# Graph transformer layer with edge attention, linear attention and routed experts

A Trainium2 kernel in raw Bass, and a series of changes to it. Each change is traced through the code, then its result is given.

The kernel places the 20000 edges in rows of S = 4 slots and scatters their records to `table_d` through staging tiles on the Pool engine. For each of RT = 49 tiles it gathers one query row and four key/value rows per partition into one of KVB = 4 buffers. The vector engine forms logits, the scalar engine exponentiates them, and the value slices are weighted, slices 0 and 1 by the vector engine and 2 and 3 by the scalar engine. The tensor engine then sums the slices in a PSUM bank, and one-hot matmuls merge the tile rows into node rows of `Y`; the token mixing, an output projection and routed experts share the same residual `X`. Semaphores order the engines and the DMAs, and `Steps.link` makes the vector engine wait for the linked instruction of its own before it goes on.

## The inputs

The reference program's inputs, by name, type and shape:

~~~text
x: float32 [1250, 512]
src: int32 [20000]
dst: int32 [20000]
edge_attr_8: float32 [20000, 8]
L0_gnn_Wq: float32 [512, 512]
L0_gnn_bq: float32 [512]
L0_gnn_Wk: float32 [512, 512]
L0_gnn_bk: float32 [512]
L0_gnn_Wv: float32 [512, 512]
L0_gnn_bv: float32 [512]
L0_gnn_Wo: float32 [512, 512]
L0_gnn_bo: float32 [512]
L0_mix_w_qkv: float32 [1536, 512]
L0_mix_w_out: float32 [512, 512]
L0_mix_gamma: float32 [512]
L0_ffn_Wg: float32 [512, 8]
L0_ffn_W1: float32 [8, 512, 1024]
L0_ffn_b1: float32 [8, 1024]
L0_ffn_W2: float32 [8, 1024, 512]
L0_ffn_b2: float32 [8, 512]
~~~

## The kernel

This version passes the check below. Parts that the changes do not touch are left out, as marked.

~~~python
import numpy as np
import concourse.bass as bass
from concourse import mybir
from contextlib import ExitStack
F32, BF16, I32 = mybir.dt.float32, mybir.dt.bfloat16, mybir.dt.int32
ALU, ACT, AX = mybir.AluOpType, mybir.ActivationFunctionType, mybir.AxisListType
P = 128
N, D = 1250, 512
HEADS, DK = 8, 64
E = 20000
NT = (N + P - 1) // P
NPAD = NT * P
LAST = N - (NT - 1) * P
KC = D // P
EPS = 1e-5
EP = 125
ET = E // EP
EG = 4
GROUPS = ET // EG
TURN = 4
KVB = 4
SD = 2
SG = 10
LG = 16
S = 4
ROWS = N + E // S
RT = (ROWS + P - 1) // P
MG = (RT + 3) // 4
REC = 2 + HEADS
BIG = 1e30
NOBODY = 1e6
NONODE = 4096.0
YW = DK + 1
NE, HID = 8, 1024
HC = HID // P
TOPK = 2
XT = (TOPK * N + NE * (P - 1) + NE) // P
HH = HID // 512
NCH = [(0, 512), (512, 512), (1024, N - 1024)]
KB = 1024
class Steps:
    def __init__(self, eng, sem):
        self.eng, self.sem, self.done, self.base, self.k = eng, sem, 0, None, 0
    def link(self, ins):
        ins.then_inc(self.sem, 1)
        self.k += 1
        self.eng.wait_ge(self.sem, self.k + (self.done if self.base is None else self.base))
    def enter(self, n, per_turn):
        self.done += self.k
        self.k, self.per_turn = 0, per_turn
        self.base = n * per_turn + self.done
    def leave(self, turns):
        assert self.k == self.per_turn, self.k
        self.done += turns * self.per_turn
        self.base, self.k = None, 0
def gps_layer(nc, x, src, dst, edge_attr, Wq, bq, Wk, bk, Wv, bv, Wo, bo, w_qkv, w_out, gamma,
              Wg, W1, b1, W2, b2, out):
    ctx = ExitStack()
    with ctx:
        base = ((nc.sbuf_base + 63) // 64) * 64
        def at(name, kb, shape, dt=F32):
            return place(name, shape, dt, base + int(kb * KB))
        def place(name, shape, dt, offset):
            size = int(np.prod(shape[1:])) * mybir.dt.size(dt)
            assert offset + size <= base + 206 * KB, name
            return nc.alloc_sbuf_tensor_at(name, shape, dt, offset=offset)
        def sem(name):
            return ctx.enter_context(nc.semaphore(name))
# ... lines 69 to 89 left out
        X = at("X", 16, [P, NT, D])
        att = at("att", 90, [P, ET * HEADS])
        empty = at("empty", 104, [P, RT * S, REC])
        onehot_lo = at("onehot_lo", 100, [P, TURN, EG, P], BF16)
        before = at("before", 97, [P, 2, EG, P], BF16)
        src_i = at("src_i", 112, [P, ET], I32)
        dst_i = at("dst_i", 112.75, [P, ET], I32)
        part_i = at("part_i", 113.5, [P, ET], I32)
        lo_b = at("lo_b", 114.25, [P, ET], BF16)
        hi_b = at("hi_b", 114.625, [P, ET], BF16)
        records = at("records", 120, [P, ET, REC])
        place_i = at("place_i", 126.25, [P, ET], I32)
        stage_r = [at(f"stage_r{j}", 126.875 + 0.40625 * j, [P, SG, REC]) for j in range(2)]
        stage_i = [at(f"stage_i{j}", 127.6875 + 0.0625 * j, [P, SG], I32) for j in range(2)]
        onehot_loT = at("onehot_loT", 128, [P, ET, P], BF16)
        onehot_hi = at("onehot_hi", 168, [P, ET, NT], BF16)
        count = at("count", 172, [P, ET, NT])
        upto = at("upto", 178.5, [P, ET, NT])
        within = at("within", 185, [P, ET, NT])
        first_b = at("first_b", 191.5, [P, ET, 2, NT], BF16)
        first_f = at("first_f", 198, [P, ET, NT])
        first_i = at("first_i", 172, [P, ET, NT], I32)
        halves_i = at("halves_i", 178.5, [P, ET, NT], I32)
        found = at("found", 172, [P, LG, 2, NT])
        parts = at("parts", 174, [P, ET, 2])
# ... lines 115 to 127 left out
        XNT = at("XNT", 36, [P, KC, NPAD])
# ... lines 129 to 136 left out
        QT = at("QT", 56, [P, KC, NPAD])
        qs = [at(f"qs{j}", 76 + 2 * j, [P, D]) for j in range(2)]
        KT = at("KT", 172, [P, KC, NPAD])
        KE = at("KE", 36, [P, NT, D])
        V = at("V", 128, [P, NT, D])
# ... lines 142 to 154 left out
        qrec = at("qrec", sm + 0.625, [P, HEADS])
        table = at("table", 6, [P, RT, S, REC])
        YR = at("YR", 44, [P, RT, HEADS, YW])
        kv_at = [148, 166, 184, 16]
        KV = [at(f"KV{b}", kv_at[b], [P, S, 2 * D]) for b in range(KVB)]
        QG = [at(f"QG{b}", kv_at[b] + 16, [P, D]) for b in range(KVB)]
        logit = at("logit", 145.125, [P, KVB, S, HEADS])
        prob = at("prob", 145.625, [P, KVB, S, HEADS])
        rowmax = at("rowmax", 143.5625, [P, RT, HEADS])
        rowfloor = at("rowfloor", 146.125, [P, HEADS])
        idx = [at(f"idx{b}", 13.6875 + 0.03125 * b, [P, S + 1], I32) for b in range(KVB)]
        nodes8 = at("nodes8", 202, [P, RT, HEADS])
        LT = at("LT", 148, [HEADS, RT * P])
        seg = at("seg", 173.25, [HEADS, RT * P + 1])
        nodes_c = at("nodes_c", 198.4375, [HEADS, 4 * P + 1])
        node_off = at("node_off", 205.5, [P, RT])
        Mrow = at("Mrow", 202, [P, RT, HEADS])
        onehot_n = at("onehot_n", 148, [P, 4, 2 * P])
        Y = at("Y", 176, [P, NT + 1, HEADS, YW])
        yden = at("yden", 202, [P, NT, HEADS])
        YN = at("YN", 44, [P, NT, D])
        YT = at("YT", 64, [P, KC, NPAD])
        Wo_s = at("Wo_s", 84, [P, KC, D])
        HT = at("HT", 36, [P, KC, NPAD])
# ... lines 179 to 209 left out
        psum = ctx.enter_context(nc.psum_tensor("psum", [P, 8, 512], F32))
        bank = [psum[:, i, :] for i in range(8)]
        def bf(b):
            return bank[b][:, 0:256].bitcast(BF16)
        sent_h = nc.dram_tensor("tokens_by_expert", [XT * P, D], F32, kind="Internal").ap()
        got_y = nc.dram_tensor("expert_rows", [XT * P, D], F32, kind="Internal").ap()
        q_dram = nc.dram_tensor("q_rows", [NPAD, D], F32, kind="Internal").ap()
        x_dram = nc.dram_tensor("residual", [NPAD, D], F32, kind="Internal").ap()
        kv_dram = nc.dram_tensor("kv_rows", [NPAD, 2 * D], F32, kind="Internal").ap()
        table_d = nc.dram_tensor("sorted_edges", [RT * P * S, REC], F32, kind="Internal").ap()
        names = """consts edges_in pad_ready x_in empty_ready empty_out onehot_lo_ready loT_psum loT_ready
            same_psum before_ready counts_psum counts_ready first_ready rowcount_ready prefix_psum
            found_psum places_ready staged dve gp xn_ready tr_psum tr_done unit_psum send_ready
            kt_psum kmax_ready kt_exp ke_psum ke_done q_sub q_exp q_ready qt_psum qt_done ctx_psum
            ctx_ready m_psum m_ready mix_psum mix_copied mixvar_ready mixstd_ready var_ready
            std_ready kv_zero idx_ready pv_act logit_ready prob_ready pv_ready y_psum y_copied lt_psum
            lt_done nodes_ready seg_chunk m_back m_scan w_ready w_exp onehot_n_ready yr_scaled
            merge_psum merged yn_ready yt_psum yt_done wo_psum wo_done x_away x_back xs_ready
            lin_psum lin_done zero_ready zero_out den_ready parts_ready experts_in tokens_sent
            th_psum th_ready hid_psum hid_biased hid_ready hidT_psum hidT_ready ye_psum ye_ready
            owners_ready both_ready ranks_psum combined back_zero x_done h_ready ht_psum ht_done
            r_psum r_ready r_exp out_done records_ready act_passed pool_passed""".split()
        q = {n: sem(n) for n in names}
        scat = [sem(f"scattered{j}") for j in range(2)]
        gath = [sem(f"gathered{j}") for j in range(KVB)]
        sent = [sem(f"sent{j}") for j in range(2)]
        hrow_in = [sem(f"hrow_in{j}") for j in range(2)]
        y_out = [sem(f"y_out{j}") for j in range(2)]
        back_in = [sem(f"back_in{j}") for j in range(4)]
        wts = {n: sem("in_" + n) for n in ("wqkv", "raw", "rawo", "bias", "gamma", "table", "wo", "wg", "b1", "b2")}
        q = type("Semaphores", (), q)
        block = ctx.enter_context(nc.Block())
        def in_turns(eng, step):
            assert GROUPS == TURN * NT
            for g in range(TURN):
                step(g, 0, g, max(0, 2 - g), 0)
            with eng.Fori(1, NT - 1) as n:
                for u in range(TURN):
                    step(n * TURN + u, n, u, 0, 0)
            for g in range(GROUPS - TURN, GROUPS + 2):
                step(g, g // TURN, g % TURN, 0, max(0, 1 + g - GROUPS))
        def apart(eng):
            eng.sem_inc(q.act_passed if eng.engine == mybir.EngineType.Activation else q.pool_passed, 1)
        @block.sync
        def _(sp):
# ... lines 255 to 257 left out
            sp.wait_ge(q.pad_ready, 2)
            sp.dma_start(src_i[0:EP, :], src.rearrange("(p t) -> p t", t=ET)).then_inc(q.edges_in, 16)
            sp.dma_start(dst_i[0:EP, :], dst.rearrange("(p t) -> p t", t=ET)).then_inc(q.edges_in, 16)
            sp.dma_start(att[0:EP, :], edge_attr.rearrange("(p t) h -> p (t h)", t=ET)).then_inc(q.edges_in, 16)
            for i, w in enumerate((Wq, Wk, Wv)):
                sp.dma_start(Wqkv[:, i, :, :], w.rearrange("(k p) d -> p k d", p=P)).then_inc(wts["wqkv"], 16)
            def row(to, b, arrived):
                sp.dma_start(to[:, :], b.rearrange("(a d) -> a d", a=1).broadcast_to([P, D])).then_inc(arrived, 16)
            for t, b in ((bias_q, bq), (bias_k, bk), (bias_v, bv), (bias_o, bo)):
                row(t, b, wts["bias"])
            sp.wait_ge(q.empty_ready, 1)
            sp.dma_start(table_d.rearrange("(p r) c -> p (r c)", p=P), empty[:, :, :]).then_inc(q.empty_out, 16)
            sp.wait_ge(q.zero_ready, 1)
            sp.dma_start(sent_h.rearrange("(t p) d -> p t d", p=P), zero_rows[:, :].unsqueeze(1).broadcast_to([P, XT, D])).then_inc(q.zero_out, 16)
            sp.wait_ge(q.empty_out, 16)
            sp.dma_start(raw_o[:, :, :], w_out.rearrange("(g p) d -> p g d", p=P)).then_inc(wts["rawo"], 16)
            with sp.Fori(0, NT) as n:
                for u in range(3):
                    rows = (q_dram if u == 0 else kv_dram).rearrange("(t p) d -> p t d", p=P)[:, bass.ds(n, 1), :] \
                        .rearrange("p a d -> p (a d)")
                    sp.wait_ge(q.send_ready, n * 3 + u + 1)
                    sp.dma_start(rows if u == 0 else rows[:, (u - 1) * D:u * D], send[u % 2][:, :]).then_inc(sent[u % 2], 16)
            sp.dma_start(raw[:, :, :], w_qkv.rearrange("(g p) d -> p g d", p=P)).then_inc(wts["raw"], 16)
            sp.wait_ge(q.places_ready, 1)
            row(gamma_b, gamma, wts["gamma"])
            for j in range(2):
                sp.wait_ge(scat[j], 16 * (ET // 2))
            sp.dma_start(table[:, :, :, :], table_d.rearrange("(t p s) c -> p t (s c)", p=P, s=S)
                         .rearrange("p t (s c) -> p t s c", s=S)).then_inc(wts["table"], 16)
            for i in range(NT):
                sp.wait_ge(q.x_done, i + 1)
                sp.dma_start(x_dram[i * P:(i + 1) * P, :], X[:, i, :]).then_inc(q.x_away, 16)
            sp.wait_ge(q.y_psum, RT)
            sp.dma_start(X[:, :, :], x_dram.rearrange("(t p) d -> p t d", p=P)).then_inc(q.x_back, 16)
            sp.wait_ge(q.merged, RT + 2)
            sp.dma_start(Wo_s[:, :, :], Wo.rearrange("(k p) d -> p k d", p=P)).then_inc(wts["wo"], 16)
            def load_expert(e):
                sp.dma_start(W1_s[:, e % 2, :].rearrange("p (k h) -> p k h", k=KC), W1[e, :, :].rearrange("(k p) h -> p k h", p=P)).then_inc(q.experts_in, 16)
                sp.dma_start(W2_s[:, e % 2, :].rearrange("p (k d) -> p k d", k=HC), W2[e, :, :].rearrange("(k p) d -> p k d", p=P)).then_inc(q.experts_in, 16)
                sp.wait_ge(q.experts_in, 32 * (e + 1))
            load_expert(0)
            load_expert(1)
            sp.wait_ge(q.yn_ready, NT)
            sp.dma_start(b1_all[:, :, :], b1.rearrange("(a e) h -> a e h", a=1).broadcast_to([P, NE, HID])).then_inc(wts["b1"], 16)
            sp.dma_start(Wg_s[:, :, :], Wg.rearrange("(k p) e -> p k e", p=P)).then_inc(wts["wg"], 16)
            sp.wait_ge(q.wo_psum, NT)
            sp.dma_start(b2_all[:, :, :], b2.rearrange("(a e) d -> a e d", a=1).broadcast_to([P, NE, D])).then_inc(wts["b2"], 16)
            sp.wait_ge(q.owners_ready, 1)
            for e in range(2, NE):
# ... lines 307 to 314 left out
        def _(gp):
# ... lines 316 to 341 left out
                                     pattern=[[-P, NT]], channel_multiplier=-1))
            gp.memset(empty[:, :, 0:1], NOBODY)
            gp.memset(empty[:, :, 1:2], NONODE)
            gp.memset(empty[:, :, 2:REC], -BIG).then_inc(q.empty_ready, 1)
            gp.wait_ge(q.places_ready, 1)
            gp.wait_ge(q.empty_out, 16)
            def scatter(n, b, left):
                if left is not None:
                    gp.wait_ge(scat[b], left)
                    apart(gp)
                gp.tensor_copy(stage_i[b][:, :], place_i[:, bass.ds(n * SG, SG)])
                gp.tensor_copy(stage_r[b][:, :, :], records[:, bass.ds(n * SG, SG), :]).then_inc(q.staged, 1)
                gp.wait_ge(q.staged, n + 1)
                apart(gp)
                for j in range(SG):
                    gp.indirect_dma_start(table_d, bass.IndirectOffsetOnAxis(ap=stage_i[b][0:EP, j:j + 1], axis=0),
                                          stage_r[b][0:EP, j, :], None,
                                          bounds_check=RT * P * S - 1, oob_is_err=False).then_inc(scat[b], 16)
            scatter(0, 0, None)
            scatter(1, 1, None)
            with gp.Fori(1, ET // SG // 2) as n:
                for b in range(2):
                    scatter(n * 2 + b, b, n * (16 * SG))
            gp.wait_ge(q.ke_done, NT)
            def clear(b):
                gp.memset(QG[b][:, :], 0.0)
                gp.memset(KV[b][:, :, :], 0.0).then_inc(q.kv_zero, 1)
                gp.wait_ge(q.kv_zero, b + 1)
            for b in range(KVB - 1):
                clear(b)
            gp.wait_ge(wts["table"], 16)
            gp.wait_ge(sent[0], 16 * 2 * NT)
            gp.wait_ge(sent[1], 16 * NT)
            def gather(t, b):
                gp.tensor_copy(idx[b][:, 0:S], table[:, bass.ds(t, 1), :, 0].rearrange("p a s -> p (a s)"))
                gp.tensor_copy(idx[b][:, S:S + 1], table[:, bass.ds(t, 1), 0, 1]).then_inc(q.idx_ready, 1)
                gp.wait_ge(q.idx_ready, t + 1)
                apart(gp)
                gp.indirect_dma_start(QG[b][:, :], None, q_dram,
                                      bass.IndirectOffsetOnAxis(ap=idx[b][:, S:S + 1], axis=0),
                                      bounds_check=N - 1, oob_is_err=False).then_inc(gath[b], 16)
                for s in range(S):
                    gp.indirect_dma_start(KV[b][:, s, :], None, kv_dram,
                                          bass.IndirectOffsetOnAxis(ap=idx[b][:, s:s + 1], axis=0),
                                          bounds_check=N - 1, oob_is_err=False).then_inc(gath[b], 16)
            for t in range(KVB):
                if t == KVB - 1:
                    gp.wait_ge(q.x_away, 16 * NT)
                    clear(t)
                gather(t, t)
            with gp.Fori(0, (RT - KVB) // KVB) as n:
                for u in range(KVB):
                    gp.wait_ge(q.y_psum, n * KVB + u + 1)
                    apart(gp)
                    gather(n * KVB + u + KVB, u)
            for t in range(RT // KVB * KVB, RT):
                gp.wait_ge(q.y_psum, t - KVB + 1)
                gather(t, t % KVB)
            gp.wait_ge(q.w_exp, 1)
            with gp.Fori(0, RT) as t:
                y = YR[:, bass.ds(t, 1), :, :].rearrange("p a h d -> p (a h) d")
                gp.tensor_tensor(y, y, rowmax[:, bass.ds(t, 1), :].rearrange("p a h -> p (a h)").unsqueeze(2)
                                 .broadcast_to([P, HEADS, YW]), ALU.mult).then_inc(q.yr_scaled, 1)
            gp.wait_ge(q.owners_ready, 1)
            for i in range(NT):
                for k in range(TOPK):
                    gp.indirect_dma_start(sent_h, bass.IndirectOffsetOnAxis(ap=pos_i[:, k, i:i + 1], axis=0), hn[:, i, :], None,
                                          bounds_check=XT * P - 1, oob_is_err=False).then_inc(q.tokens_sent, 16)
            gp.wait_ge(q.tokens_sent, 16 * NT * TOPK)
            def load_rows(i, b):
                gp.dma_start(hrow[:, b, :], sent_h.rearrange("(t p) d -> p t d", p=P)[:, bass.ds(i, 1), :]
                             .rearrange("p a d -> p (a d)")).then_inc(hrow_in[b], 16)
            def store_rows(i, b):
                gp.dma_start(got_y.rearrange("(t p) d -> p t d", p=P)[:, bass.ds(i, 1), :]
                             .rearrange("p a d -> p (a d)"), yt[:, b, :]).then_inc(y_out[b], 16)
# ... lines 417 to 436 left out
            for m in range(NT * TOPK):
# ... lines 438 to 440 left out
                gp.indirect_dma_start(back[:, m % 4, :], None, got_y, bass.IndirectOffsetOnAxis(ap=pos_i[:, k, i:i + 1], axis=0),
                                      bounds_check=XT * P - 1, oob_is_err=False).then_inc(back_in[m % 4], 16)
        @block.scalar
        def _(act):
            act.wait_ge(q.consts, 1)
            act.wait_ge(q.var_ready, 1)
            act.activation(rstd[:, :], mv[:, :, 1], ACT.Sqrt, bias=eps_c[:, :]).then_inc(q.std_ready, 1)
            def transposed(g, to):
                act.wait_ge(q.tr_psum, g + 1)
                act.copy(to, bank[g % 2][:, :].rearrange("p (a b) -> p a b", a=KC)).then_inc(q.tr_done, 1)
# ... lines 451 to 497 left out
                act.activation(rstd[:, i:i + 1], mv[:, i, 1:2], ACT.Sqrt, bias=eps_c[:, :]).then_inc(q.mixstd_ready, 1)
            act.wait_ge(q.x_done, NT)
            act.nop().then_inc(q.y_copied, KVB)
            def exp_rows(t, b):
                act.wait_ge(q.logit_ready, t + 1)
                act.activation(prob[:, b, :, :], logit[:, b, :, :], ACT.Exp).then_inc(q.prob_ready, 1)
                act.wait_ge(q.prob_ready, t + 1)
                for s in range(SD, S):
                    for h in range(HEADS):
                        val = KV[b][:, s, D + h * DK:D + (h + 1) * DK]
                        a = act.activation(val, val, ACT.Copy, scale=prob[:, b, s, h:h + 1])
                a.then_inc(q.pv_act, 1)
            def copy_rows(t, b):
                act.wait_ge(q.y_psum, t + 1)
                apart(act)
                act.copy(YR[:, bass.ds(t, 1), :, 0:DK],
                         bank[b][:, :].rearrange("p (a h d) -> p a h d", a=1, h=HEADS)).then_inc(q.y_copied, 1)
            exp_rows(0, 0)
            with act.Fori(0, RT // KVB) as n:
                for u in range(KVB):
                    exp_rows(n * KVB + u + 1, (u + 1) % KVB)
                    copy_rows(n * KVB + u, u)
            copy_rows(RT - 1, (RT - 1) % KVB)
            for g in range(MG):
                w = min(4 * P, RT * P - 4 * P * g)
                act.wait_ge(q.lt_psum, g + 1)
                act.copy(LT[:, 4 * P * g:4 * P * g + w], bank[g % 2][0:HEADS, 0:w]).then_inc(q.lt_done, 1)
            act.wait_ge(q.w_ready, 1)
# ... lines 526 to 529 left out
            act.wait_ge(q.var_ready, 2)
            act.activation(rstd[:, :], mv[:, :, 1], ACT.Sqrt, bias=eps_c[:, :]).then_inc(q.std_ready, 1)
            for i in range(NT):
                act.wait_ge(q.ht_psum, i + 1)
# ... lines 534 to 536 left out
            def copy_tokens(i, b):
                act.wait_ge(q.th_psum, i + 1)
                act.copy(hTt[:, b, :, :], bank[0][:, :].rearrange("p (a b) -> p a b", a=KC)).then_inc(q.th_ready, 1)
            def expert_tile(i, b, last=False):
                act.wait_ge(q.hid_biased, i + 1)
                act.activation(hid[:, b, :], hid[:, b, :], ACT.Gelu_apprx_tanh).then_inc(q.hid_ready, 1)
                if not last:
                    copy_tokens(i + 1, 1 - b)
                act.wait_ge(q.hidT_psum, i + 1)
                act.copy(hidT[:, 0, :, :], psum[:, 3:5, :].rearrange("p a (c n) -> p (a c) n", c=4)).then_inc(q.hidT_ready, 1)
# ... lines 547 to 552 left out
        def _(pe):
            pe.wait_ge(q.consts, 1)
            def transpose_tile(g, of):
                if g >= 2:
                    pe.wait_ge(q.tr_done, g - 1)
                for c in range(KC):
                    mm = nc.tensor.transpose(bank[g % 2][:, c * P:(c + 1) * P], of[:, c * P:(c + 1) * P], ident[:, :])
                mm.then_inc(q.tr_psum, 1)
# ... lines 561 to 606 left out
            def look_up(g, b):
                for c in range(LG):
                    mm = nc.tensor.matmul(bank[6 + b][:, c * 2 * NT:(c + 1) * 2 * NT],
                                          onehot_loT[:, bass.ds(g * LG + c, 1), :].rearrange("p a b -> p (a b)"),
                                          first_b[:, bass.ds(g * LG + c, 1), :, :].rearrange("p a b c -> p (a b c)"), start=True, stop=True)
                mm.then_inc(q.found_psum, 1)
# ... lines 613 to 622 left out
            def project(u, i, w_of):
                if u >= 2:
                    pe.wait_ge(q.lin_done, u - 1)
                for c in range(KC):
                    mm = nc.tensor.matmul(bank[2 + u % 2][:, :], XNT[:, c, i * P:(i + 1) * P], w_of(c), start=c == 0, stop=c == KC - 1)
                mm.then_inc(q.lin_psum, 1)
# ... lines 629 to 676 left out
                mm.then_inc(q.mix_psum, 1)
            pe.wait_ge(q.x_done, NT)
            def sum_rows(t, b):
                pe.wait_ge(q.pv_ready, t + 1)
                pe.wait_ge(q.y_copied, t + 1)
                for s in range(S):
                    if s == SD:
                        pe.wait_ge(q.pv_act, t + 1)
                    mm = nc.tensor.matmul(bank[b][:, :], ident[:, :], KV[b][:, s, D:2 * D], start=s == 0, stop=s == S - 1)
                mm.then_inc(q.y_psum, 1)
            with pe.Fori(0, RT // KVB) as n:
                for u in range(KVB):
                    sum_rows(n * KVB + u, u)
            for t in range(RT // KVB * KVB, RT):
                sum_rows(t, t % KVB)
            pe.wait_ge(q.nodes_ready, 1)
            pe.wait_ge(q.y_copied, RT + KVB)
            for g in range(MG):
                if g >= 2:
# ... lines 696 to 700 left out
                for t in ts:
                    mm = nc.tensor.transpose(bank[2 + g % 2][0:HEADS, (t % 4) * P:(t % 4 + 1) * P], nodes8[:, t, :], ident[:, :])
                mm.then_inc(q.lt_psum, 1)
            pe.wait_ge(q.m_scan, 1)
            for t in range(RT):
                mm = nc.tensor.transpose(bank[4][:, t * HEADS:(t + 1) * HEADS], LT[:, t * P:(t + 1) * P], ident[0:HEADS, 0:HEADS])
            mm.then_inc(q.m_back, 1)
            def merge(t, j):
                pe.wait_ge(q.onehot_n_ready, t + 1)
                pe.wait_ge(q.yr_scaled, t + 1)
                pe.wait_ge(q.merged, t + 1)
                for b in range(2):
                    for h in range(2):
                        mm = nc.tensor.matmul(bank[4 * (j % 2) + 2 * b + h][:, 0:4 * YW], onehot_n[:, j, b * P:(b + 1) * P],
                                              YR[:, bass.ds(t, 1), 4 * h:4 * h + 4, :].rearrange("p a h d -> p (a h d)"),
                                              start=True, stop=True)
                mm.then_inc(q.merge_psum, 1)
# ... lines 718 to 754 left out
            def transpose_tokens(b, count):
                pe.wait_ge(hrow_in[b], count)
                for c in range(KC):
                    mm = nc.tensor.transpose(bank[0][:, c * P:(c + 1) * P], hrow[:, b, c * P:(c + 1) * P], ident[:, :])
                mm.then_inc(q.th_psum, 1)
            def up(i, b):
                slot = pe.value_load(owner_slot[0:1, bass.ds(i, 1)], min_val=0, max_val=1)
                need = pe.value_load(owner_need[0:1, bass.ds(i, 1)], min_val=32, max_val=32 * NE)
                pe.wait_ge(q.experts_in, need)
                pe.wait_ge(q.th_ready, i + 1)
                for h in range(HH):
                    for c in range(KC):
                        mm = nc.tensor.matmul(bank[1 + h][:, :], hTt[:, b, c, :],
                                              W1_s[:, bass.ds(slot, 1), c * HID + h * 512:c * HID + (h + 1) * 512].rearrange("p a n -> p (a n)"),
                                              start=c == 0, stop=c == KC - 1)
                mm.then_inc(q.hid_psum, 1)
                return slot
            def down(i, b):
                slot = pe.value_load(owner_slot[0:1, bass.ds(i, 1)], min_val=0, max_val=1)
                pe.wait_ge(q.hidT_ready, i + 1)
                pe.wait_ge(q.ye_ready, i + 1)
                for c in range(HC):
                    mm = nc.tensor.matmul(bank[5 + b][:, :], hidT[:, 0, c, :],
                                          W2_s[:, bass.ds(slot, 1), c * D:(c + 1) * D].rearrange("p a n -> p (a n)"),
                                          start=c == 0, stop=c == HC - 1)
                mm.then_inc(q.ye_psum, 1)
            def transpose_hidden(i, b):
                pe.wait_ge(q.hid_ready, i + 1)
                for c in range(HC):
                    mm = nc.tensor.transpose(bank[3 + c // 4][:, (c % 4) * P:(c % 4 + 1) * P], hid[:, b, c * P:(c + 1) * P], ident[:, :])
                mm.then_inc(q.hidT_psum, 1)
# ... lines 786 to 805 left out
        def _(dve):
            v = Steps(dve, q.dve)
            V_ = nc.vector
            def norm_stats(of):
                for i in range(NT):
                    v.link(V_.bn_stats(stats[:, :], of(i)))
                    v.link(V_.bn_aggr(mv[:, i, :], stats[:, :]))
            dve.wait_ge(q.x_in, 32)
            norm_stats(lambda i: X[:, i, :])
            dve.nop().then_inc(q.var_ready, 1)
            dve.wait_ge(q.std_ready, 1)
            v.link(V_.reciprocal(rstd[:, :], rstd[:, :]))
            for i in range(NT):
                if i >= 2:
                    dve.wait_ge(q.tr_psum, i - 1)
                V_.tensor_scalar(xn[i % 2][:, :], X[:, i, :], mv[:, i, 0:1], rstd[:, i:i + 1], ALU.subtract, ALU.mult).then_inc(q.xn_ready, 1)
            dve.wait_ge(q.consts, 1)
            dve.wait_ge(q.edges_in, 48)
# ... lines 824 to 830 left out
            V_.tensor_copy(records[:, :, 1], src_i[:, :])
            V_.tensor_copy(records[:, :, 2:REC], att[:, :].rearrange("p (t h) -> p t h", h=HEADS)).then_inc(q.records_ready, 1)
            def send_rows(n, u):
                dve.wait_ge(q.unit_psum, n * 3 + u + 1)
                if not (isinstance(n, int) and n == 0 and u < 2):
                    dve.wait_ge(sent[u % 2], (n * 32, n * 16, n * 32 + 16)[u])
                V_.tensor_tensor(send[u % 2][:, :], bank[6 + u % 2][:, :], (bias_q, bias_k, bias_v)[u][:, :], ALU.add).then_inc(q.send_ready, 1)
            def sort_dve(g, n, u, first, last):
                if not last:
                    if not isinstance(g, int) or g >= TURN:
                        dve.wait_ge(q.counts_psum, g - 3)
                    V_.tensor_tensor(onehot_lo[:, u, :, :], iotab[:, :].unsqueeze(1).broadcast_to([P, EG, P]),
                                     lo_b[:, bass.ds(g * EG, EG)].unsqueeze(2).broadcast_to([P, EG, P]), ALU.is_equal).then_inc(q.onehot_lo_ready, 1)
                if not first:
                    dve.wait_ge(q.same_psum, g - 1)
                    if not isinstance(g, int) or g >= 4:
                        dve.wait_ge(q.counts_psum, g - 3)
                    V_.tensor_tensor(before[:, u % 2, :, :], bank[2 + u % 2].rearrange("p (a b) -> p a b", a=EG),
                                     lowb[:, :].unsqueeze(1).broadcast_to([P, EG, P]), ALU.mult).then_inc(q.before_ready, 1)
                if u > 0 and not last:
                    send_rows(n, u - 1)
# ... lines 852 to 902 left out
            def q_finish(i):
                dve.wait_ge(q.q_exp, i + 1)
                t = qs[i % 2][:, :].rearrange("p (h d) -> p h d", h=HEADS)
                v.link(V_.tensor_reduce(qsum[:, :], t, AX.X, ALU.add))
                v.link(V_.reciprocal(qrec[:, :], qsum[:, :]))
                v.link(V_.tensor_scalar(qrec[:, :], qrec[:, :], DK ** -0.5, None, ALU.mult))
                V_.tensor_tensor(t, t, qrec[:, :].unsqueeze(2).broadcast_to([P, HEADS, DK]), ALU.mult).then_inc(q.q_ready, 1)
            for i in range(NT):
                dve.wait_ge(q.lin_psum, i + 1)
# ... lines 912 to 940 left out
            for c in range(KC):
                dve.wait_ge(q.m_psum, c + 1)
                V_.tensor_scalar(Mx[:, c, :], bank[4 + c % 2][:, :], krec[:, c:c + 1], None, ALU.mult).then_inc(q.m_ready, 1)
            dve.wait_ge(wts["gamma"], 16)
            def mix_finish(i):
                dve.wait_ge(q.mixstd_ready, i + 1)
                v.link(V_.reciprocal(rstd[:, i:i + 1], rstd[:, i:i + 1]))
                m = mixo[i % 2][:, :]
                V_.tensor_scalar(m, bank[2 + i % 3][:, :], mv[:, i, 0:1], rstd[:, i:i + 1], ALU.subtract, ALU.mult).then_inc(q.mix_copied, 1)
                dve.wait_ge(q.mix_copied, i + 1)
                v.link(V_.tensor_tensor(m, m, gamma_b[:, :], ALU.mult))
                V_.tensor_tensor(X[:, i, :], X[:, i, :], m, ALU.add).then_inc(q.x_done, 1)
                dve.wait_ge(q.x_done, i + 1)
# ... lines 954 to 956 left out
                V_.bn_aggr(mv[:, i, :], stats[:, :]).then_inc(q.mixvar_ready, 1)
                dve.wait_ge(q.mixvar_ready, i + 1)
                if i >= 1:
                    mix_finish(i - 1)
            mix_finish(NT - 1)
            dve.wait_ge(wts["table"], 16)
            def multiply(b, arrived):
                dve.wait_ge(gath[b], arrived)
                k = KV[b][:, :, 0:D]
                v.link(V_.tensor_tensor(k, k, QG[b][:, :].unsqueeze(1).broadcast_to([P, S, D]), ALU.mult))
            def logits(t, b):
                k, lg = KV[b][:, :, 0:D], logit[:, b, :, :]
                rm = rowmax[:, bass.ds(t, 1), :].rearrange("p a h -> p (a h)")
                v.link(V_.tensor_reduce(lg, k.rearrange("p s (h d) -> p s h d", h=HEADS), AX.X, ALU.add))
                v.link(V_.scalar_tensor_tensor(lg, lg, DK ** -0.5, table[:, bass.ds(t, 1), :, 2:REC]
                                               .rearrange("p a s h -> p (a s) h"), ALU.mult, ALU.add))
                v.link(V_.tensor_reduce(rm, lg.rearrange("p s h -> p h s"), AX.X, ALU.max))
                v.link(V_.tensor_scalar(rowfloor[:, :], rm, -BIG / 10, None, ALU.max))
                V_.tensor_tensor(lg, lg, rowfloor[:, :].unsqueeze(1).broadcast_to([P, S, HEADS]), ALU.subtract).then_inc(q.logit_ready, 1)
            def weigh(t, b):
                dve.wait_ge(q.prob_ready, t + 1)
                p, val = prob[:, b, :, :], KV[b][:, :, D:2 * D].rearrange("p s (h d) -> p s h d", h=HEADS)
                V_.tensor_tensor(val[:, 0:SD], val[:, 0:SD], p[:, 0:SD].unsqueeze(3).broadcast_to([P, SD, HEADS, DK]), ALU.mult).then_inc(q.pv_ready, 1)
                V_.tensor_reduce(YR[:, bass.ds(t, 1), :, DK].rearrange("p a h -> p (a h)"), p.rearrange("p s h -> p h s"),
                                 AX.X, ALU.add).then_inc(q.den_ready, 1)
            multiply(0, 16 * (S + 1))
            logits(0, 0)
            with dve.Fori(0, RT // KVB) as n:
                v.enter(n, 5 * KVB)
                for u in range(KVB):
                    t = n * KVB + u
                    multiply((u + 1) % KVB, (n + (u + 1) // KVB) * (16 * (S + 1)) + 16 * (S + 1))
                    weigh(t, u)
                    logits(t + 1, (u + 1) % KVB)
            v.leave(RT // KVB)
            weigh(RT - 1, (RT - 1) % KVB)
            dve.wait_ge(q.den_ready, RT)
            v.link(V_.tensor_copy(nodes8[:, :, :], table[:, :, 0, 1:2].broadcast_to([P, RT, HEADS])))
            v.link(V_.tensor_tensor(node_off[:, :], table[:, :, 0, 1], nodebase[:, :], ALU.subtract))
            dve.nop().then_inc(q.nodes_ready, 1)
            dve.wait_ge(q.y_psum, RT)
            V_.memset(seg[:, RT * P:RT * P + 1], -BIG)
            v.link(V_.memset(nodes_c[:, 0:1], -1.0))
            for g in range(MG):
                w = min(4 * P, RT * P - 4 * P * g)
                dve.wait_ge(q.lt_psum, g + 1)
                V_.tensor_copy(nodes_c[:, 1:w + 1], bank[2 + g % 2][0:HEADS, 0:w]).then_inc(q.seg_chunk, 1)
                dve.wait_ge(q.seg_chunk, g + 1)
# ... lines 1005 to 1012 left out
            V_.tensor_tensor(rowmax[:, :, :], rowmax[:, :, :], Mrow[:, :, :], ALU.subtract).then_inc(q.w_ready, 1)
            v.link(V_.memset(Y[:, :, :, :], 0.0))
            dve.wait_ge(q.w_exp, 1)
            dve.nop().then_inc(q.merged, 2)
            def node_onehot(t, j):
                V_.tensor_scalar(onehot_n[:, j, :], iota256[:, :], node_off[:, bass.ds(t, 1)], None, ALU.is_equal).then_inc(q.onehot_n_ready, 1)
            def block_of(t):
                return dve.value_load(block_i[0:1, bass.ds(t, 1)], min_val=0, max_val=NT - 1)
            def add_rows(t, j, blk):
                dve.wait_ge(q.merged, t + 2)
                dve.wait_ge(q.merge_psum, t + 1)
                y = Y[:, bass.ds(blk, 2), :, :].rearrange("p a (g h) d -> p (a g) (h d)", g=2)
                V_.tensor_tensor(y, y, psum[:, 4 * j:4 * j + 4, 0:4 * YW], ALU.add).then_inc(q.merged, 1)
            assert RT % 4 == 1
            node_onehot(0, 0)
            node_onehot(1, 1)
            with dve.Fori(0, RT // 4 - 1) as n:
                blocks = [block_of(n * 4 + j) for j in range(4)]
                for j in range(4):
                    node_onehot(n * 4 + j + 2, (j + 2) % 4)
                    add_rows(n * 4 + j, j % 2, blocks[j])
            for t in range(RT - 5, RT):
                if t + 2 < RT:
                    node_onehot(t + 2, (t + 2) % 4)
                add_rows(t, t % 2, block_of(t))
            dve.wait_ge(q.merged, RT + 2)
            v.link(V_.tensor_scalar(yden[:, :, :], Y[:, 0:NT, :, DK], 1e-37, None, ALU.max))
            v.link(V_.reciprocal(yden[:, :, :], yden[:, :, :]))
            for i in range(NT):
                V_.tensor_tensor(YN[:, i, :].rearrange("p (h d) -> p h d", h=HEADS), Y[:, i, :, 0:DK],
                                 yden[:, i, :].unsqueeze(2).broadcast_to([P, HEADS, DK]), ALU.mult).then_inc(q.yn_ready, 1)
            dve.wait_ge(q.x_back, 16)
            for i in range(NT):
# ... lines 1046 to 1051 left out
            dve.nop().then_inc(q.var_ready, 1)
            dve.wait_ge(q.std_ready, 2)
            v.link(V_.reciprocal(rstd[:, :], rstd[:, :]))
            for i in range(NT):
                V_.tensor_scalar(hn[:, i, :], X[:, i, :], mv[:, i, 0:1], rstd[:, i:i + 1], ALU.subtract, ALU.mult).then_inc(q.h_ready, 1)
            dve.wait_ge(q.r_psum, 1)
            def over(a):
                return a[:, :].unsqueeze(2).broadcast_to([P, NT, NE])
# ... lines 1060 to 1078 left out
            v.link(V_.tensor_tensor(both[:, :, :], pick[:, 0, :, :], pick[:, 1, :, :], ALU.add))
            V_.tensor_tensor(both[:, :, :], both[:, :, :], over(valid), ALU.mult).then_inc(q.both_ready, 1)
            v.link(V_.tensor_tensor(picked[:, :, :, :], pick[:, :, :, :], rp[:, :, :].unsqueeze(1).broadcast_to([P, TOPK, NT, NE]), ALU.mult))
            v.link(V_.tensor_reduce(gate[:, :, :], picked[:, :, :, :], AX.X, ALU.add))
# ... lines 1083 to 1116 left out
            def hidden_bias(i, b):
                e = dve.value_load(owner_i[0:1, bass.ds(i, 1)], min_val=0, max_val=NE - 1)
                dve.wait_ge(q.hid_psum, i + 1)
                V_.tensor_tensor(hid[:, b, :], psum[:, 1:3, :].rearrange("p a n -> p (a n)"),
                                 b1_all[:, bass.ds(e, 1), :].rearrange("p a n -> p (a n)"), ALU.add).then_inc(q.hid_biased, 1)
            def result_bias(i, b, stored):
                e = dve.value_load(owner_i[0:1, bass.ds(i, 1)], min_val=0, max_val=NE - 1)
                if stored is not None:
                    dve.wait_ge(y_out[b], stored)
                dve.wait_ge(q.ye_psum, i + 1)
                V_.tensor_tensor(yt[:, b, :], bank[5 + b][:, :], b2_all[:, bass.ds(e, 1), :].rearrange("p a n -> p (a n)"),
                                 ALU.add).then_inc(q.ye_ready, 1)
# ... lines 1129 to 1137 left out
            for m in range(NT * TOPK):
# ... lines 1139 to 1143 left out
                V_.scalar_tensor_tensor(X[0:r, i, :], back[0:r, m % 4, :], gate[0:r, k, i:i + 1], X[0:r, i, :],
                                        ALU.mult, ALU.add).then_inc(q.combined, 1)
def rows_of(i):
    return P if i < NT - 1 else LAST
_INS = ["x", "src", "dst", "edge_attr_8", "L0_gnn_Wq", "L0_gnn_bq", "L0_gnn_Wk", "L0_gnn_bk", "L0_gnn_Wv", "L0_gnn_bv",
        "L0_gnn_Wo", "L0_gnn_bo", "L0_mix_w_qkv", "L0_mix_w_out", "L0_mix_gamma", "L0_ffn_Wg", "L0_ffn_W1", "L0_ffn_b1",
        "L0_ffn_W2", "L0_ffn_b2"]
def kernel(**inputs):
# ... lines 1152 to 1155 left out
    for name in _INS:
        a = np.ascontiguousarray(inputs[name])
        arrays[f"in_{name}"] = a
        args.append(nc.dram_tensor(f"in_{name}", a.shape, mybir.dt.from_np(a.dtype), kind="ExternalInput").ap())
    args.append(nc.dram_tensor("out_x", (N, D), F32, kind="ExternalOutput").ap())
# ... lines 1161 to 1164 left out
~~~

## The check

Each version is built for the chip and then run in the instruction-level simulator with its race detector on. The run must end, and the outputs must be finite and agree with the reference within bounds. A version can fail by a data race (a PSUM bank conflict among them), a semaphore race, a deadlock, NaN or inf, wrong values, a read of memory that it has not written, or a refusal by the build. The simulator fills memory that was never written with NaN and refuses most reads of bytes that still belong to an earlier tile.

## Change 1, to the kernel above

~~~diff
--- before.py
+++ after.py
@@ -19,7 +19,6 @@
 GROUPS = ET // EG
 TURN = 4
 KVB = 4
-SD = 2
 SG = 10
 LG = 16
 S = 4
@@ -222,7 +221,7 @@
             found_psum places_ready staged dve gp xn_ready tr_psum tr_done unit_psum send_ready
             kt_psum kmax_ready kt_exp ke_psum ke_done q_sub q_exp q_ready qt_psum qt_done ctx_psum
             ctx_ready m_psum m_ready mix_psum mix_copied mixvar_ready mixstd_ready var_ready
-            std_ready kv_zero idx_ready pv_act logit_ready prob_ready pv_ready y_psum y_copied lt_psum
+            std_ready kv_zero idx_ready logit_ready prob_ready pv_ready y_psum y_copied lt_psum
             lt_done nodes_ready seg_chunk m_back m_scan w_ready w_exp onehot_n_ready yr_scaled
             merge_psum merged yn_ready yt_psum yt_done wo_psum wo_done x_away x_back xs_ready
             lin_psum lin_done zero_ready zero_out den_ready parts_ready experts_in tokens_sent
@@ -501,12 +500,6 @@
             def exp_rows(t, b):
                 act.wait_ge(q.logit_ready, t + 1)
                 act.activation(prob[:, b, :, :], logit[:, b, :, :], ACT.Exp).then_inc(q.prob_ready, 1)
-                act.wait_ge(q.prob_ready, t + 1)
-                for s in range(SD, S):
-                    for h in range(HEADS):
-                        val = KV[b][:, s, D + h * DK:D + (h + 1) * DK]
-                        a = act.activation(val, val, ACT.Copy, scale=prob[:, b, s, h:h + 1])
-                a.then_inc(q.pv_act, 1)
             def copy_rows(t, b):
                 act.wait_ge(q.y_psum, t + 1)
                 apart(act)
@@ -680,8 +673,6 @@
                 pe.wait_ge(q.pv_ready, t + 1)
                 pe.wait_ge(q.y_copied, t + 1)
                 for s in range(S):
-                    if s == SD:
-                        pe.wait_ge(q.pv_act, t + 1)
                     mm = nc.tensor.matmul(bank[b][:, :], ident[:, :], KV[b][:, s, D:2 * D], start=s == 0, stop=s == S - 1)
                 mm.then_inc(q.y_psum, 1)
             with pe.Fori(0, RT // KVB) as n:
@@ -960,13 +951,11 @@
                     mix_finish(i - 1)
             mix_finish(NT - 1)
             dve.wait_ge(wts["table"], 16)
-            def multiply(b, arrived):
+            def logits(t, b, arrived):
                 dve.wait_ge(gath[b], arrived)
-                k = KV[b][:, :, 0:D]
-                v.link(V_.tensor_tensor(k, k, QG[b][:, :].unsqueeze(1).broadcast_to([P, S, D]), ALU.mult))
-            def logits(t, b):
                 k, lg = KV[b][:, :, 0:D], logit[:, b, :, :]
                 rm = rowmax[:, bass.ds(t, 1), :].rearrange("p a h -> p (a h)")
+                v.link(V_.tensor_tensor(k, k, QG[b][:, :].unsqueeze(1).broadcast_to([P, S, D]), ALU.mult))
                 v.link(V_.tensor_reduce(lg, k.rearrange("p s (h d) -> p s h d", h=HEADS), AX.X, ALU.add))
                 v.link(V_.scalar_tensor_tensor(lg, lg, DK ** -0.5, table[:, bass.ds(t, 1), :, 2:REC]
                                                .rearrange("p a s h -> p (a s) h"), ALU.mult, ALU.add))
@@ -976,18 +965,16 @@
             def weigh(t, b):
                 dve.wait_ge(q.prob_ready, t + 1)
                 p, val = prob[:, b, :, :], KV[b][:, :, D:2 * D].rearrange("p s (h d) -> p s h d", h=HEADS)
-                V_.tensor_tensor(val[:, 0:SD], val[:, 0:SD], p[:, 0:SD].unsqueeze(3).broadcast_to([P, SD, HEADS, DK]), ALU.mult).then_inc(q.pv_ready, 1)
+                V_.tensor_tensor(val, val, p.unsqueeze(3).broadcast_to([P, S, HEADS, DK]), ALU.mult).then_inc(q.pv_ready, 1)
                 V_.tensor_reduce(YR[:, bass.ds(t, 1), :, DK].rearrange("p a h -> p (a h)"), p.rearrange("p s h -> p h s"),
                                  AX.X, ALU.add).then_inc(q.den_ready, 1)
-            multiply(0, 16 * (S + 1))
-            logits(0, 0)
+            logits(0, 0, 16 * (S + 1))
             with dve.Fori(0, RT // KVB) as n:
                 v.enter(n, 5 * KVB)
                 for u in range(KVB):
                     t = n * KVB + u
-                    multiply((u + 1) % KVB, (n + (u + 1) // KVB) * (16 * (S + 1)) + 16 * (S + 1))
+                    logits(t + 1, (u + 1) % KVB, (n + (u + 1) // KVB) * (16 * (S + 1)) + 16 * (S + 1))
                     weigh(t, u)
-                    logits(t + 1, (u + 1) % KVB)
             v.leave(RT // KVB)
             weigh(RT - 1, (RT - 1) % KVB)
             dve.wait_ge(q.den_ready, RT)
@@ -1016,26 +1003,23 @@
             dve.nop().then_inc(q.merged, 2)
             def node_onehot(t, j):
                 V_.tensor_scalar(onehot_n[:, j, :], iota256[:, :], node_off[:, bass.ds(t, 1)], None, ALU.is_equal).then_inc(q.onehot_n_ready, 1)
-            def block_of(t):
-                return dve.value_load(block_i[0:1, bass.ds(t, 1)], min_val=0, max_val=NT - 1)
-            def add_rows(t, j, blk):
-                dve.wait_ge(q.merged, t + 2)
+            def add_rows(t, j):
+                blk = dve.value_load(block_i[0:1, bass.ds(t, 1)], min_val=0, max_val=NT - 1)
                 dve.wait_ge(q.merge_psum, t + 1)
                 y = Y[:, bass.ds(blk, 2), :, :].rearrange("p a (g h) d -> p (a g) (h d)", g=2)
                 V_.tensor_tensor(y, y, psum[:, 4 * j:4 * j + 4, 0:4 * YW], ALU.add).then_inc(q.merged, 1)
+                dve.wait_ge(q.merged, t + 3)
             assert RT % 4 == 1
             node_onehot(0, 0)
             node_onehot(1, 1)
             with dve.Fori(0, RT // 4 - 1) as n:
-                blocks = [block_of(n * 4 + j) for j in range(4)]
                 for j in range(4):
                     node_onehot(n * 4 + j + 2, (j + 2) % 4)
-                    add_rows(n * 4 + j, j % 2, blocks[j])
+                    add_rows(n * 4 + j, j % 2)
             for t in range(RT - 5, RT):
                 if t + 2 < RT:
                     node_onehot(t + 2, (t + 2) % 4)
-                add_rows(t, t % 2, block_of(t))
-            dve.wait_ge(q.merged, RT + 2)
+                add_rows(t, t % 2)
             v.link(V_.tensor_scalar(yden[:, :, :], Y[:, 0:NT, :, DK], 1e-37, None, ALU.max))
             v.link(V_.reciprocal(yden[:, :, :], yden[:, :, :]))
             for i in range(NT):
~~~

The change gives all value weighting to the vector engine, folds `multiply` into a `logits` that now runs before `weigh`, and moves the `q.merged` wait to the end of `add_rows`. Two things are to be checked: whether `q.pv_ready` alone covers all S slices of `KV[b]` that `sum_rows` reads, and whether every read of `Y`, in `add_rows` and for `yden`, follows the previous addition's completion.

`weigh` takes `val` as `KV[b][:, :, D:2 * D]`, all S = 4 slices, multiplies it in one `tensor_tensor`, and that instruction carries `.then_inc(q.pv_ready, 1)`. It runs 12 × 4 times in the loop and once for `RT - 1`, 49 in all. `sum_rows` waits for `q.pv_ready` at `t + 1` before its first matmul. The gathered rows are there by then, because `logits` for tile t waits on `gath[b]` one step before `weigh(t, u)` on the same queue. From tile 4 on, `logits(t + 1, ...)` needs a gather that waits for `q.y_psum` at t − 2, which needs `weigh` no later than tile t − 3, so running it first closes no circle. Five links in `logits`, four calls a turn, make the 20 of `v.enter(n, 5 * KVB)`. One semaphore covers all slices.

`q.merged` starts at 2 from `dve.nop().then_inc(q.merged, 2)`, after the linked `memset` of `Y`. Addition t raises it to t + 3, and `dve.wait_ge(q.merged, t + 3)` stands directly after it. The next addition is issued behind that wait, and t = 48 waits for 51 ahead of `yden`. Every read of `Y` follows the previous write.

Verdict: it passes the check.

Result: the version passed the check.

## Change 2, to the kernel above

~~~diff
--- before.py
+++ after.py
@@ -501,12 +501,6 @@
             def exp_rows(t, b):
                 act.wait_ge(q.logit_ready, t + 1)
                 act.activation(prob[:, b, :, :], logit[:, b, :, :], ACT.Exp).then_inc(q.prob_ready, 1)
-                act.wait_ge(q.prob_ready, t + 1)
-                for s in range(SD, S):
-                    for h in range(HEADS):
-                        val = KV[b][:, s, D + h * DK:D + (h + 1) * DK]
-                        a = act.activation(val, val, ACT.Copy, scale=prob[:, b, s, h:h + 1])
-                a.then_inc(q.pv_act, 1)
             def copy_rows(t, b):
                 act.wait_ge(q.y_psum, t + 1)
                 apart(act)
@@ -680,8 +674,6 @@
                 pe.wait_ge(q.pv_ready, t + 1)
                 pe.wait_ge(q.y_copied, t + 1)
                 for s in range(S):
-                    if s == SD:
-                        pe.wait_ge(q.pv_act, t + 1)
                     mm = nc.tensor.matmul(bank[b][:, :], ident[:, :], KV[b][:, s, D:2 * D], start=s == 0, stop=s == S - 1)
                 mm.then_inc(q.y_psum, 1)
             with pe.Fori(0, RT // KVB) as n:
~~~

The change removes the scalar engine's scaling of value slices from `exp_rows` and the `q.pv_act` wait from `sum_rows`, leaving `weigh` as printed. Two things are to be checked: whether every slice of `KV[b]` that `sum_rows` adds has been multiplied by its `prob`, and whether `q.pv_ready` orders all writes to those slices before the matmuls read them.

`weigh` multiplies `val[:, 0:SD]` by `p[:, 0:SD]`, and SD is 2, so it scales slices 0 and 1. The deleted loop ran `for s in range(SD, S)`, slices 2 and 3, and `exp_rows` now stops after writing `prob`. `sum_rows` still adds all four slices through `ident`. Each row becomes p0·v0 + p1·v1 + v2 + v3, while `weigh` still reduces all four entries of `p` into column `DK` of `YR`, the denominator that later reaches `yden`. Empty slots suffer too: their index `NOBODY` = 1e6 is past `bounds_check=N - 1`, so the slot keeps an earlier tile's row or zeros. The zero `prob` that used to cancel such a row in slices 2 and 3 is no longer applied.

Slices 0 and 1 are written by the very instruction that increments `q.pv_ready`. Slices 2 and 3 are written by the gathers, and `multiply` waits on `gath[b]` for that tile before `weigh` is issued. The wait at `t + 1` in `sum_rows` therefore orders every write, and no wait on `q.pv_act` remains. The kernel runs to its end without a race, but half the values enter the sum unweighted.

Verdict: it gives wrong values.

Result: the version gave wrong values.

~~~text
output 0 (1250, 512): relative error 1.434e-01 (under 2e-2 is asked for); farthest at (722, 38): 1.7492810487747192 for -1.5057096481323242
~~~

## Change 3, on top of change 1

~~~diff
--- before.py
+++ after.py
@@ -1008,7 +1008,6 @@
                 dve.wait_ge(q.merge_psum, t + 1)
                 y = Y[:, bass.ds(blk, 2), :, :].rearrange("p a (g h) d -> p (a g) (h d)", g=2)
                 V_.tensor_tensor(y, y, psum[:, 4 * j:4 * j + 4, 0:4 * YW], ALU.add).then_inc(q.merged, 1)
-                dve.wait_ge(q.merged, t + 3)
             assert RT % 4 == 1
             node_onehot(0, 0)
             node_onehot(1, 1)
~~~

The change deletes the wait for `q.merged` at `t + 3` that ended `add_rows`. Two things are to be checked: whether each `add_rows` reads `Y` only after the preceding addition to overlapping blocks has been written, and whether the `yden` step reads `Y` only after the last addition has completed.

Each `add_rows` reads and writes `Y[:, bass.ds(blk, 2), :, :]`, and addition t brings `q.merged` to t + 3 when it completes. Between additions t and t + 1 stand a `node_onehot` at most, which does not touch `Y`, a `value_load`, and the wait for `q.merge_psum` at t + 2. The matching `merge` waits for `q.merged` at t + 2, which is the initial 2 plus t additions, numbers 0 to t − 1. That chain proves addition t − 1 complete and says nothing of addition t. `blk` is a run-time value from 0 to `NT - 1`, and nothing keeps neighbouring two-block ranges apart. The Trainium skill's page "VectorE: DVE Perf Modes" states that the DRAIN does not make a same-engine read-after-write safe. Addition t + 1 thus reads `Y` unordered against addition t's write: a data race. For t = 46 and 47 not even a `node_onehot` lies between.

The `yden` step is a second fault. `v.link` waits only after its own instruction, so nothing holds that read of `Y` until `q.merged` reaches 51. The additions run earlier, so their race is met first.

Verdict: it fails with a data race.

Result: the version failed with a data race.

~~~text
RaceCondition: Single-core race (core 0)
READ(Y_166) without proper synchronization with prior op WRITE(Y_166) which is DVE instruction #823, but this READ is only synchronized with DVE instructions through #821.
Prior Instruction I-5766 : DVE TensorTensor out=[dt.float32@Y_166_set:R[DVE_tmp_5771][[5720, 128], [1, 1040]]] in=[dt.float32@Y_166_set:R[DVE_tmp_5771][[5720, 128], [1, 1040]], dt.float32@psum_set:[[4096, 128], [512, 4], [1, 260]]] op=AluOpType.add  update:S[merged]++1
Current Instruction I-5794 : DVE TensorTensor out=[dt.float32@Y_166_set:R[DVE_tmp_5799][[5720, 128], [1, 1040]]] in=[dt.float32@Y_166_set:R[DVE_tmp_5799][[5720, 128], [1, 1040]], dt.float32@psum_set+2048:[[4096, 128], [512, 4], [1, 260]]] op=AluOpType.add  update:S[merged]++1
~~~
